# A change to a kernel

A Trainium2 kernel in Tile for eight cores. Each change is traced through the code before it is run; then its result is given, and at the end why.

## The inputs

From the reference program:

~~~python
kernel_name = 'mk_decoder_preln_d1_seqx_r4_003765'
~~~

The reference program's inputs, by name, type and shape, before any split over the cores:

~~~text
x: bfloat16 [4, 1024, 256]
ctx_2048: bfloat16 [4, 64, 512]
L0_attn_w_qkva: bfloat16 [256, 768]
L0_attn_gamma: bfloat16 [256]
L0_xattn_Wq: bfloat16 [256, 1024]
L0_xattn_Wkv: bfloat16 [512, 2048]
L0_xattn_null_kv: bfloat16 [2, 64]
L0_xattn_Wout: bfloat16 [1024, 256]
L0_xattn_ln_scale: bfloat16 [256]
L0_xattn_ln_bias: bfloat16 [256]
L0_ffn_w_gate: bfloat16 [1024, 256]
L0_ffn_w_up: bfloat16 [1024, 256]
L0_ffn_w_down: bfloat16 [256, 1024]
~~~

## The kernel

This version passes the check below. Parts that the changes do not touch are left out, as marked.

~~~python
import concourse.bass as bass
import concourse.tile as tile
from concourse import mybir
from concourse.libnrt import PhysicalAddress, get_dma_mask_from_physical, logical_to_physical_core_id
ALU = mybir.AluOpType
ACTF = mybir.ActivationFunctionType
AX = mybir.AxisListType
ET = mybir.EngineType
BF = mybir.dt.bfloat16
F32 = mybir.dt.float32
F16 = mybir.dt.float16
ALL = ("core_a", "core_b", "hbm")
MAGIC = 12582912.0
def input_shard_spec():
    return {
        "x": (("core_a", "core_b"), None, None),
        "L0_xattn_Wq": (None, ALL),
        "L0_xattn_Wout": (ALL, None),
        "L0_ffn_w_gate": (ALL, None),
        "L0_ffn_w_up": (ALL, None),
        "L0_ffn_w_down": (None, ALL),
    }
def _peers(arm):
    base = arm.logical - arm.logical % 8
    def to(rank):
        ph = logical_to_physical_core_id(base + rank, arm.pa.node_id)
        pa = PhysicalAddress.from_phys(ph, node_id=arm.pa.node_id)
        mask = get_dma_mask_from_physical(arm.pa.phys, ph)
        return dict(pid=pa.pnc, routing_id=pa.rid, dma_engine_mask=mask)
    def frm(rank):
        ph = logical_to_physical_core_id(base + rank, arm.pa.node_id)
        return bin(get_dma_mask_from_physical(ph, arm.pa.phys)).count("1")
    return arm.logical % 8, to, frm
SIM_SAFE = 75.0
Q4_FLOOR = 1e-5 * (1e-5 ** 0.5)
def kernel(tc, ins, outs):
    nc = tc.nc
    V, S, G, T = nc.vector, nc.scalar, nc.gpsimd, nc.tensor
    x = ins["x"]
    def AP(k):
        t = ins[k]
        return t[tuple(slice(None) for _ in t.shape)]
    out = outs[0]
    GROUP = [list(range(8))]
# ... lines 45 to 48 left out
    ):
        def big(name, dt=F32, shape=None):
            return pp.tile(shape or [128, 1024], dt, name=name, tag="big", bufs=2)
        def sm(name, dt=F32, shape=None):
            return pp.tile(shape or [128, 512], dt, name=name, tag="sm", bufs=4)
        def ct(name, shape, dt):
            return cp.tile(shape, dt, name=name)
# ... lines 56 to 58 left out
        S.dma_start(out=xt[:, 4:8], in_=xsrc[:, 4:8])
# ... lines 60 to 81 left out
        wf = ct("wf", [128, 3, 256], BF)
# ... lines 83 to 88 left out
        xo = ct("xo", [128, 4, 256], BF)
        nc.sync.dma_start(out=xo[:], in_=x[0, bass.ds(half * 512, 512)].rearrange("(t p) d -> p t d", p=128))
        lnsb = ct("lnsb", [128, 256], BF)
        lnbb = ct("lnbb", [128, 256], BF)
# ... lines 93 to 99 left out
        ident = ct("ident", [128, 128], BF)
        G.affine_select(out=ident[:], in_=onesb[:], pattern=[[-1, 128]], compare_op=ALU.is_equal, fill=0.0, base=0, channel_multiplier=1)
        eps5 = ct("eps5", [128, 1], F32)
        V.memset(eps5[:], 1e-5)
        nh = ct("nh", [128, 1], F32)
        V.memset(nh[:], -0.5)
        wst = ct("wst", [128, 4], F32)
        m1536 = ct("m1536", [128, 1], F32)
# ... lines 108 to 118 left out
        idenh = ct("idenh", [128, 128], F16)
        G.tensor_copy(idenh[:], ident[:])
        hsel = ct("hsel", [128, 8, 16], BF)
        G.memset(hsel[:], 0.0)
        for R in range(8):
            G.memset(hsel[0:64, R, 2 * R:2 * R + 1], 1.0)
            G.memset(hsel[64:128, R, 2 * R + 1:2 * R + 2], 1.0)
        esel = ct("esel", [16, 8, 128], BF)
        def warm(n, where=None):
            pwm = (where or big)("pwm", F32, [128, 512])
            for _ in range(n):
                T.matmul(pwm[:], lhsT=wrm[:, 0:128], rhs=wrm[:], start=True, stop=True)
        yT = ct("yT", [128, 2, 512], BF)
        av = ct("av", [128, 8, 520], BF)
        wsg = ct("wsg", [128, 8, 4], F32)
        nbg = ct("nbg", [128, 8, 1], F32)
        nst = ct("nst", [128, 1], F32)
        fw = ct("fw", [128, 8, 768], BF)
# ... lines 137 to 141 left out
        ) as cc:
# ... lines 143 to 156 left out
            tv = ct("tv", [128, 8], F32)
            def proj(hf, g):
                d = sm("pqkv%d" % g)
                for c in range(2):
                    T.matmul(d[:], lhsT=wg[:, c, g], rhs=xnT[:, hf, c], start=(c == 0), stop=(c == 1))
                return d
            ALLE = {ET.PE, ET.Activation, ET.DVE, ET.Pool}
            with tc.manual_schedule(engines=ALLE):
# ... lines 165 to 169 left out
                sts = {t: wp.tile([128, 6], F32, name="st1", bufs=6) for t in (0, 1, 2, 4, 5, 6)}
# ... lines 171 to 201 left out
                def kvmm(g):
                    for c in range(4):
                        T.matmul(pk[:, g], lhsT=wkv[:, c, g], rhs=ctxT[:, c], start=(c == 0), stop=(c == 3))
                def kvev(g, dst, scl):
                    for h2 in range(2):
                        ps_ = slice(h2 * 64, h2 * 64 + 64)
                        S.activation(dst[ps_, :, h2, :], pk[ps_, g].rearrange("p (b k) -> p b k", b=4), ACTF.Copy, scale=scl)
                pxs = [sm("px", BF, [128, 2, 512]) for _ in range(2)]
                def xn1(tt):
                    hf, t = tt // 4, tt % 4
                    xn = wp.tile([128, 256], BF, name="xn", bufs=8)
                    V.tensor_scalar(xn[:], xt[:, tt], mv1[:, tt, 0:1], r1[:, tt:tt + 1], ALU.subtract, ALU.mult)
                    for c in range(2):
                        T.transpose(pxs[hf][:, c, t * 128:(t + 1) * 128], xn[:, c * 128:(c + 1) * 128], ident[:])
                kvmm(0)
                for tt in range(4):
# ... lines 218 to 229 left out
                a0 = proj(0, 2)
                S.activation(a_s[:, 0], a0[:], ACTF.Sigmoid)
                kv0 = proj(0, 1)
                for tt in range(5, 8):
                    xn1(tt)
                V.tensor_copy(xnT[:, 1], pxs[1][:])
                V.tensor_tensor_scan(sc[:, 0], a_s[:, 0], kv0[:], 0.0, ALU.mult, ALU.add)
                a1 = proj(1, 2)
                S.activation(a_s[:, 1], a1[:], ACTF.Sigmoid)
# ... lines 239 to 271 left out
                pes = [sm("pe", BF, [16, 4, 128]) for _ in range(2)]
                for g in range(2):
                    for i in range(4):
                        T.transpose(pes[g][:, i], hsel[:, g * 4 + i], ident[:])
                    V.tensor_copy(esel[:, g * 4:g * 4 + 4], pes[g][:])
                cc.wait_inc(s_y, n_y.pop(), acquire=[yT[:]])
                warm(2)
                S.preload_act_table_set("natural_log_exp_and_others")
# ... lines 280 to 289 left out
                def norm2(u):
                    px2 = sm("px2", BF, [128, 2, 256])
                    for i in range(2):
                        t = 2 * u + i
                        x2n = wp.tile([128, 256], BF, name="x2n")
                        V.tensor_scalar(x2n[:], x2[:, t], mv2[:, t, 0:1], r2[:, t:t + 1], ALU.subtract, ALU.mult)
                        for c in range(2):
                            T.transpose(px2[:, c, i * 128:(i + 1) * 128], x2n[:, c * 128:(c + 1) * 128], ident[:])
                    S.copy(x2T[:, :, u * 256:(u + 1) * 256], px2[:])
                def sums():
                    wsp = sm("wsp", F32, [128, 4])
                    T.matmul(wsp[:], lhsT=ones[:], rhs=wsum[:], start=True, stop=True)
                    V.tensor_copy(wst[:], wsp[:])
                    return cc.remote_dma_broadcast_einops(wsg[:], wst[:], remote_sem=s_ws, repeat="R p f -> S p R f")
                def bound():
                    S.activation(sqA[:], snd[:, :, 0, 0:256].rearrange("p b (c j) -> p c b j", c=2), ACTF.Square)
                    S.activation(sqN[:].rearrange("p c h -> p (c h)"), snd[:, 0, 0, 512:516], ACTF.Square)
                def bound2():
                    pnrm = sm("pnrm", F32, [128, 512])
                    for c in range(2):
                        T.matmul(pnrm[:], lhsT=onesb[:], rhs=sqA[:, c].rearrange("p b j -> p (b j)"), start=(c == 0), stop=(c == 1))
                    pnr2 = sm("pnr2", F32, [128, 2])
                    for c in range(2):
                        T.matmul(pnr2[:], lhsT=onesb[:], rhs=sqN[:, c], start=(c == 0), stop=(c == 1))
                    n3 = ct("n3", [128, 3], F32)
                    V.tensor_copy(n3[:, 1:3], pnr2[:])
                    V.tensor_reduce(n3[:, 0:1], pnrm[:], axis=AX.X, op=ALU.max)
                    V.tensor_reduce(nst[:], n3[:], axis=AX.X, op=ALU.max)
                    return cc.remote_dma_broadcast_einops(nbg[:], nst[:], remote_sem=s_nb, repeat="R p f -> S p R f")
# ... lines 319 to 327 left out
                lvs = [wp.tile([128, 2], F32, name="lv2") for _ in range(2)]
                def stats2(u):
                    s2s = [wp.tile([128, 6], F32, name="st2") for _ in range(2)]
                    for i in range(2):
                        V.bn_stats(s2s[i][:], x2[:, 2 * u + i])
                    for i in range(2):
                        V.bn_aggr(mv2[:, 2 * u + i], s2s[i][:])
                    us = slice(2 * u, 2 * u + 2)
                    S.activation(lvs[u][:], mv2[:, us, 1], ACTF.Ln, bias=eps5[:])
                    S.activation(r2[:, us], lvs[u][:], ACTF.Exp, scale=-0.5)
                V.tensor_tensor(x2[:, 0:2], pys[0][:], xo[:, 0:2], ALU.add)
                n_ws = sums()
                stats2(0)
                bound()
                V.tensor_tensor(x2[:, 2:4], pys[1][:], xo[:, 2:4], ALU.add)
                norm2(0)
                cc.wait_inc(s_av, n_av, acquire=[av[:]])
                P = ct("P", [128, 8, 512], BF)
                H = [slice(0, 256), slice(256, 512)]
                def sims(u, R4):
                    pst = big("pst", F32, [128, 4, 256])
                    for i in range(4):
                        R = R4 * 4 + i
                        for c in range(2):
                            T.matmul(pst[:, i], lhsT=av[:, R, c * 128:(c + 1) * 128], rhs=x2T[:, c, H[u]], start=(c == 0), stop=(c == 1))
                    S.activation(P[:, R4 * 4:R4 * 4 + 4, H[u]], pst[:], ACTF.Exp)
                stats2(1)
                sims(0, 0)
                norm2(1)
                n_nb = bound2()
                sims(0, 1)
                for t in range(4):
                    G.tensor_tensor(x2b[:, t], x2[:, t], lnbb[:], ALU.add)
                cc.wait_inc(s_ws, n_ws, acquire=[wsg[:]])
                cc.wait_inc(s_nb, n_nb, acquire=[nbg[:]])
                anul = ct("anul", [128, 2, 16], BF)
                for c in range(2):
                    V.tensor_copy(anul[:, c].rearrange("p (r n) -> p r n", r=8), av[:, :, 512 + 2 * c:514 + 2 * c])
                nsel = ct("nsel", [128, 2, 16], BF)
                for o in range(2):
                    V.tensor_copy(nsel[:, o].rearrange("p (r n) -> p r n", r=8), av[:, :, 516 + 2 * o:518 + 2 * o])
                nbad = ct("nbad", [128, 1], F32)
                V.tensor_reduce(nbad[:], nbg[:].rearrange("p r f -> p f r"), axis=AX.X, op=ALU.max)
                wmean = ct("wmean", [128, 3], F32)
                V.tensor_reduce(wmean[:], wsg[:, :, 0:3].rearrange("p r f -> p f r"), axis=AX.X, op=ALU.add)
                bad = ct("bad", [128, 1], mybir.dt.int32)
                V.tensor_scalar(bad[:], nbad[:], (SIM_SAFE / 16.0) ** 2, None, ALU.is_gt)
                V.tensor_scalar(wmean[:], wmean[:], 1.0 / 262144.0, 1e-5, ALU.mult, ALU.max)
                wsc = ct("wsc", [128, 3], F32)
                V.reciprocal(wsc[:], wmean[:])
                th = ct("th", [128, 3, 256], F16)
                tb = ct("tb", [128, 3, 256], BF)
                for m in range(3):
                    V.tensor_scalar(th[:, m], wf[:, m], wsc[:, m:m + 1], 1536.0, ALU.mult, ALU.add)
                V.tensor_scalar(th[:], th[:], -1536.0, 1.0, ALU.add, ALU.min)
                V.tensor_scalar(tb[:], th[:], -1.0, None, ALU.max)
                Pn = ct("Pn", [16, 512], BF)
                vwn = ct("vwn", [16, 256], BF)
                sims(1, 0)
                sims(1, 1)
                for u in range(2):
                    pnt = sm("pnt", F32, [16, 256])
                    for c in range(2):
                        T.matmul(pnt[:], lhsT=anul[:, c], rhs=x2T[:, c, H[u]], start=(c == 0), stop=(c == 1))
                    S.activation(Pn[:, H[u]], pnt[:], ACTF.Exp)
                pvn = sm("pvn", BF, [16, 256])
                for o in range(2):
                    T.transpose(pvn[:, o * 128:(o + 1) * 128], nsel[:, o], ident[:])
                V.tensor_copy(vwn[:], pvn[:])
                with tc.If(nc.values_load(bad[0:1, 0:1], engines=[ET.PE, ET.DVE, ET.Activation], min_val=0, max_val=1) != 0, preferred_fallthrough_block=False):
                    mT = ct("mT", [16, 512], BF)
                    pmT = sm("pmT", BF, [16, 512])
                    for t in range(4):
                        ps = big("ps")
                        pn = sm("pn", F32, [128, 16])
                        for c in range(2):
                            lt = x2T[:, c, t * 128:(t + 1) * 128]
                            for q in range(2):
                                T.matmul(ps[:, q * 512:(q + 1) * 512], lhsT=lt, rhs=av[:, q * 4:q * 4 + 4, c * 128:(c + 1) * 128], start=(c == 0), stop=(c == 1))
                            T.matmul(pn[:], lhsT=lt, rhs=anul[:, c], start=(c == 0), stop=(c == 1))
                        nmx = wp.tile([128, 16], F32, name="nmx")
                        V.tensor_reduce(nmx[:], ps[:].rearrange("p (h k) -> p h k", h=16), axis=AX.X, op=ALU.max, negate=True)
                        nmb = wp.tile([128, 16], BF, name="nmb")
                        V.scalar_tensor_tensor(nmb[:], pn[:], -1.0, nmx[:], ALU.mult, ALU.min)
                        T.transpose(pmT[:, t * 128:(t + 1) * 128], nmb[:], ident[:])
                    V.tensor_copy(mT[:], pmT[:])
                    for u in range(2):
                        us = slice(u * 256, (u + 1) * 256)
                        pnt = sm("pnt2", F32, [16, 256])
                        for c in range(2):
                            T.matmul(pnt[:], lhsT=anul[:, c], rhs=x2T[:, c, us], start=(c == 0), stop=False)
                        T.matmul(pnt[:], lhsT=ident[0:16, 0:16], rhs=mT[:, us], start=False, stop=True)
                        S.activation(Pn[:, us], pnt[:], ACTF.Exp)
                        for R4 in range(2):
                            pst = big("pst2", F32, [128, 4, 256])
                            for i in range(4):
                                R = R4 * 4 + i
                                for c in range(2):
                                    T.matmul(pst[:, i], lhsT=av[:, R, c * 128:(c + 1) * 128], rhs=x2T[:, c, us], start=(c == 0), stop=False)
                                T.matmul(pst[:, i], lhsT=esel[:, R], rhs=mT[:, us], start=False, stop=True)
                            S.activation(P[:, R4 * 4:R4 * 4 + 4, us], pst[:], ACTF.Exp)
                rT = ct("rT", [16, 512], BF)
                def denom(u):
                    pz = sm("pz", F32, [16, 256])
                    for R in range(8):
                        T.matmul(pz[:], lhsT=hsel[:, R], rhs=P[:, R, H[u]], start=(R == 0), stop=False)
                    T.matmul(pz[:], lhsT=ident[0:16, 0:16], rhs=Pn[:, H[u]], start=False, stop=True)
                    lz = wp.tile([16, 256], F32, name="lz")
                    S.activation(lz[:], pz[:], ACTF.Ln)
                    S.activation(rT[:, H[u]], lz[:], ACTF.Exp, scale=-1.0)
                def bcast(u, R4):
                    pb = big("pb", F32, [128, 4, 256])
                    for i in range(4):
                        T.matmul(pb[:, i], lhsT=esel[:, R4 * 4 + i], rhs=rT[:, H[u]], start=True, stop=True)
                    V.tensor_tensor(P[:, R4 * 4:R4 * 4 + 4, H[u]], P[:, R4 * 4:R4 * 4 + 4, H[u]], pb[:], ALU.mult)
                denom(0)
                denom(1)
                S.preload_act_table_set("silu_and_others")
                fsnd = ct("fsnd", [128, 768], BF)
                pt = sm("pt", BF, [128, 768])
                for m in range(3):
                    for c in range(2):
                        T.transpose(pt[:, (m * 2 + c) * 128:(m * 2 + c + 1) * 128], tb[:, m, c * 128:(c + 1) * 128], ident[:])
                V.tensor_copy(fsnd[:], pt[:])
                n_fw = cc.remote_dma_broadcast_einops(fw[:], fsnd[:], remote_sem=s_fw, repeat="R p f -> S p R f")
                cc.wait_inc(s_fw, n_fw, acquire=[fw[:]])
                V.tensor_tensor(Pn[:, H[0]], Pn[:, H[0]], rT[:, H[0]], ALU.mult)
                bcast(0, 0)
                bcast(0, 1)
                bcast(1, 0)
                warm(2, sm)
                x3 = ct("x3", [128, 4, 256], F32)
                res = ct("res", [128, 4, 256], BF)
                gu = ct("gu", [128, 4, 2], F32)
                gd = ct("gd", [128, 4, 1], F32)
                fl = ct("fl", [128, 4, 1], F32)
                xiT = ct("xiT", [128, 2, 512], BF)
                ssq = ct("ssq", [128, 4], F32)
                r3 = ct("r3", [128, 4], F32)
                sx = ct("sx", [128, 4], F32)
                nm = ct("nm", [128, 4], F32)
                mx = ct("mx", [128, 4], F32)
                s1 = ct("s1", [128, 4], F32)
                vs = ct("vs", [128, 4], F32)
                r4 = ct("r4", [128, 4], F32)
                am = ct("am", [128, 4], F32)
                pos = {}
                def oproj(u):
                    po = sm("po", F32, [128, 2, 256])
                    pos[u] = po
                    for i in range(2):
                        t = 2 * u + i
                        tsl = slice(t * 128, (t + 1) * 128)
                        for R in range(8):
                            T.matmul(po[:, i], lhsT=P[:, R, tsl], rhs=av[:, R, 256:512], start=(R == 0), stop=False)
                        T.matmul(po[:, i], lhsT=Pn[:, tsl], rhs=vwn[:], start=False, stop=True)
                def ln3(u):
                    us = slice(2 * u, 2 * u + 2)
                    for i in range(2):
                        jk = wp.tile([128, 256], BF, name="jk")
                        S.activation(jk[:], pos[u][:, i], ACTF.Square, accum_out=ssq[:, 2 * u + i:2 * u + i + 1])
                    G.tensor_scalar(ssq[:, us], ssq[:, us], 1.0 / 256.0, 1e-6, ALU.mult, ALU.add)
                    G.tensor_tensor(r3[:, us], ssq[:, us], nh[:].to_broadcast([128, 2]), ALU.pow)
                    t1s = [wp.tile([128, 256], F32, name="t1") for _ in range(2)]
                    for i in range(2):
                        t = 2 * u + i
                        V.scalar_tensor_tensor(t1s[i][:], pos[u][:, i], r3[:, t:t + 1], lnsb[:], ALU.mult, ALU.mult)
                    for i in range(2):
                        t = 2 * u + i
                        V.tensor_tensor_reduce(x3[:, t], t1s[i][:], x2b[:, t], 1.0, 0.0, ALU.add, ALU.add, sx[:, t:t + 1])
                    V.tensor_scalar(nm[:, us], sx[:, us], -1.0 / 256.0, None, ALU.mult)
                xcs = {}
                def centre(u):
                    xc = wp.tile([128, 2, 256], F32, name="xc")
                    xcs[u] = xc
                    for i in range(2):
                        S.activation(xc[:, i], x3[:, 2 * u + i], ACTF.Identity, bias=nm[:, 2 * u + i:2 * u + i + 1])
                def sqx(u):
                    us = slice(2 * u, 2 * u + 2)
                    for i in range(2):
                        t = 2 * u + i
                        jk = wp.tile([128, 256], BF, name="jk")
                        S.activation(jk[:], xcs[u][:, i], ACTF.Square, accum_out=vs[:, t:t + 1])
                    G.tensor_scalar(vs[:, us], vs[:, us], 1.0 / 256.0, 1e-5, ALU.mult, ALU.add)
                    G.tensor_tensor(r4[:, us], vs[:, us], nh[:].to_broadcast([128, 2]), ALU.pow)
                    G.tensor_tensor(am[:, us], mx[:, us], r4[:, us], ALU.mult)
                xis = {}
                def quant(u):
                    us = slice(2 * u, 2 * u + 2)
                    V.tensor_reduce(mx[:, us], xcs[u][:], axis=AX.X, op=ALU.max, apply_absolute_value=True)
                    V.tensor_scalar(s1[:, us], mx[:, us], 1.0 / 127.0, Q4_FLOOR / 127.0, ALU.mult, ALU.max)
                    V.reciprocal(s1[:, us], s1[:, us])
                    for i in range(2):
                        xi = wp.tile([128, 256], F16, name="xi", bufs=4)
                        V.tensor_scalar(xi[:], xcs[u][:, i], s1[:, 2 * u + i:2 * u + i + 1], 1536.0, ALU.mult, ALU.add)
                        xis[2 * u + i] = xi
                def scales(u):
                    us = slice(2 * u, 2 * u + 2)
                    V.tensor_scalar(am[:, us], am[:, us], 1e-5, 1.0 / 127.0, ALU.max, ALU.mult)
                    for i in range(2):
                        t = 2 * u + i
                        V.tensor_scalar(gu[:, t], wmean[:, 0:2], am[:, t:t + 1], None, ALU.mult)
                    V.reciprocal(fl[:, us], gu[:, us, 1:2])
                    V.tensor_scalar(fl[:, us], fl[:, us], 1e-5 / 127.0, None, ALU.mult)
                    V.tensor_scalar(gd[:, us], gu[:, us, 1:2], wmean[:, 2:3], None, ALU.mult)
                def xit(u):
                    pxi = sm("pxi", F16, [128, 2, 256])
                    for i in range(2):
                        for c in range(2):
                            T.transpose(pxi[:, c, i * 128:(i + 1) * 128], xis[2 * u + i][:, c * 128:(c + 1) * 128], idenh[:])
                    S.activation(xiT[:, :, H[u]], pxi[:], ACTF.Identity, bias=m1536[:])
                hs, ss, his, hiTs, pgs, pus, sgs = {}, {}, {}, {}, {}, {}, {}
                def proj_mm(t, m):
                    dst = big("pgu")
                    (pgs, pus)[m][t] = dst
                    for q in range(2):
                        for c in range(2):
                            o0 = m * 256 + c * 128
                            T.matmul(dst[:, q * 512:(q + 1) * 512], lhsT=xiT[:, c, t * 128:(t + 1) * 128], rhs=fw[:, q * 4:q * 4 + 4, o0:o0 + 128], start=(c == 0), stop=(c == 1))
                def silu(t):
                    sg = wp.tile([128, 1024], F32, name="sg")
                    sgs[t] = sg
                    S.activation(sg[:], pgs[t][:], ACTF.Silu, scale=gu[:, t, 0:1])
                def hmul(t):
                    h = wp.tile([128, 1024], F32, name="h", bufs=3)
                    hs[t] = h
                    V.tensor_tensor(h[:], sgs[t][:], pus[t][:], ALU.mult)
                    hm = wp.tile([128, 1], F32, name="hm")
                    V.tensor_reduce(hm[:], h[:], axis=AX.X, op=ALU.max, apply_absolute_value=True)
                    si = wp.tile([128, 1], F32, name="si", bufs=4)
                    V.tensor_scalar(si[:], hm[:], 1.0 / 127.0, fl[:, t], ALU.mult, ALU.max)
                    s2 = wp.tile([128, 1], F32, name="s2", bufs=4)
                    V.reciprocal(s2[:], si[:])
                    dq = wp.tile([128, 1], F32, name="dq", bufs=4)
                    V.tensor_scalar(dq[:], si[:], gd[:, t], None, ALU.mult)
                    ss[t] = (s2, dq)
                def quant_h(t):
                    hi = wp.tile([128, 1024], F16, name="hi")
                    his[t] = hi
                    S.activation(hi[:], hs[t][:], ACTF.Copy, scale=ss[t][0][:], bias=1536.0)
                phs = {}
                def trans_h(t):
                    ph = sm("ph", F16, [128, 8, 128])
                    phs[t] = ph
                    for R in range(8):
                        T.transpose(ph[:, R], his[t][:, R * 128:(R + 1) * 128], idenh[:])
                def evac_h(t):
                    hiT = wp.tile([128, 8, 128], BF, name="hiT")
                    hiTs[t] = hiT
                    S.activation(hiT[:], phs[t][:], ACTF.Identity, bias=m1536[:])
                def down(t):
                    pd = sm("pd", F32, [128, 256])
                    for R in range(8):
                        T.matmul(pd[:], lhsT=hiTs[t][:, R], rhs=fw[:, R, 512:768], start=(R == 0), stop=(R == 7))
                    pds[t] = pd
                def resid(t):
                    V.scalar_tensor_tensor(res[:, t], pds[t][:], ss[t][1][:], x3[:, t], ALU.mult, ALU.add)
                pds = {}
                oproj(0)
                bcast(1, 1)
                V.tensor_tensor(Pn[:, H[1]], Pn[:, H[1]], rT[:, H[1]], ALU.mult)
                oproj(1)
                ln3(0)
                centre(0)
                quant(0)
                sqx(0)
                xit(0)
                ln3(1)
                scales(0)
                proj_mm(0, 0)
                proj_mm(0, 1)
                centre(1)
                silu(0)
                quant(1)
                xit(1)
                sqx(1)
                hmul(0)
                scales(1)
                proj_mm(1, 0)
# ... lines 607 to 609 left out
                hmul(1)
                proj_mm(2, 0)
                trans_h(0)
                silu(2)
# ... lines 614 to 638 left out
            for arm in tc.SwitchCoreId([ET.Pool, ET.SP], n=128):
# ... lines 640 to 643 left out
                else:
                    cc.wait_entry_barrier(synchronizes=[])
                    for t in range(4):
                        nc.sync.dma_start(out=ov[:, t, 0], in_=res[:, t])
                        cc.wait_inc(s_fin[t], sum(frm(r) for r in range(1, 8)), acquire=[fin[:, t]])
                        nc.sync.dma_start(out=ov[:, t, 1:8], in_=fin[:, t, 1:8])
~~~

## The check

Each version is built for the chip and then run in the instruction-level simulator with its race detector on. The run must end, and the outputs must be finite and agree with the reference within bounds. A version can fail by a data race, a semaphore race, a deadlock, NaN or inf, wrong values, a read of memory that it has not written, or a refusal by the build. The simulator fills memory that was never written with NaN and refuses most reads of bytes that still belong to an earlier tile. Tile gives a tile its slot at its first write; tiles of one tag take their slots in the order in which the code first writes them, while other ready work may be reordered; a deadlock over slots is found when the kernel is built.

## Change 1, to the kernel above

~~~diff
--- before.py
+++ after.py
@@ -213,6 +213,9 @@
                     V.tensor_scalar(xn[:], xt[:, tt], mv1[:, tt, 0:1], r1[:, tt:tt + 1], ALU.subtract, ALU.mult)
                     for c in range(2):
                         T.transpose(pxs[hf][:, c, t * 128:(t + 1) * 128], xn[:, c * 128:(c + 1) * 128], ident[:])
+                pes = big("pe", BF, [16, 8, 128])
+                for i in range(8):
+                    T.transpose(pes[:, i], hsel[:, i], ident[:])
                 kvmm(0)
                 for tt in range(4):
                     xn1(tt)
@@ -229,9 +232,10 @@
                     G.tensor_copy(nkb[ps_, 1, h2:h2 + 1], nkv[ps_, 1:2])
                 a0 = proj(0, 2)
                 S.activation(a_s[:, 0], a0[:], ACTF.Sigmoid)
-                kv0 = proj(0, 1)
                 for tt in range(5, 8):
                     xn1(tt)
+                kv0 = proj(0, 1)
+                V.tensor_copy(esel[:], pes[:])
                 V.tensor_copy(xnT[:, 1], pxs[1][:])
                 V.tensor_tensor_scan(sc[:, 0], a_s[:, 0], kv0[:], 0.0, ALU.mult, ALU.add)
                 a1 = proj(1, 2)
@@ -269,11 +273,6 @@
                 n_av = cc.remote_dma_broadcast_einops(
                     av[:], snd[:].rearrange("p b h f -> p (b h) f"), remote_sem=s_av, rearrange="R p S f -> S p R f"
                 )
-                pes = [sm("pe", BF, [16, 4, 128]) for _ in range(2)]
-                for g in range(2):
-                    for i in range(4):
-                        T.transpose(pes[g][:, i], hsel[:, g * 4 + i], ident[:])
-                    V.tensor_copy(esel[:, g * 4:g * 4 + 4], pes[g][:])
                 cc.wait_inc(s_y, n_y.pop(), acquire=[yT[:]])
                 warm(2)
                 S.preload_act_table_set("natural_log_exp_and_others")
@@ -335,14 +334,14 @@
                     us = slice(2 * u, 2 * u + 2)
                     S.activation(lvs[u][:], mv2[:, us, 1], ACTF.Ln, bias=eps5[:])
                     S.activation(r2[:, us], lvs[u][:], ACTF.Exp, scale=-0.5)
-                V.tensor_tensor(x2[:, 0:2], pys[0][:], xo[:, 0:2], ALU.add)
-                n_ws = sums()
-                stats2(0)
-                bound()
-                V.tensor_tensor(x2[:, 2:4], pys[1][:], xo[:, 2:4], ALU.add)
-                norm2(0)
-                cc.wait_inc(s_av, n_av, acquire=[av[:]])
                 P = ct("P", [128, 8, 512], BF)
+                Pn = ct("Pn", [16, 512], BF)
+                rT = ct("rT", [16, 512], BF)
+                vwn = ct("vwn", [16, 256], BF)
+                anul = ct("anul", [128, 2, 16], BF)
+                nsel = ct("nsel", [128, 2, 16], BF)
+                bad = ct("bad", [128, 1], mybir.dt.int32)
+                mT = ct("mT", [16, 512], BF)
                 H = [slice(0, 256), slice(256, 512)]
                 def sims(u, R4):
                     pst = big("pst", F32, [128, 4, 256])
@@ -350,28 +349,78 @@
                         R = R4 * 4 + i
                         for c in range(2):
                             T.matmul(pst[:, i], lhsT=av[:, R, c * 128:(c + 1) * 128], rhs=x2T[:, c, H[u]], start=(c == 0), stop=(c == 1))
+                    return pst
+                def exps(u, R4, pst):
                     S.activation(P[:, R4 * 4:R4 * 4 + 4, H[u]], pst[:], ACTF.Exp)
+                def nulls(u):
+                    pnt = sm("pnt", F32, [16, 256])
+                    for c in range(2):
+                        T.matmul(pnt[:], lhsT=anul[:, c], rhs=x2T[:, c, H[u]], start=(c == 0), stop=(c == 1))
+                    S.activation(Pn[:, H[u]], pnt[:], ACTF.Exp)
+                def denom(u, ps=None):
+                    pz = sm("pz", F32, [16, 256]) if ps is None else ps[0:16, 0:256]
+                    for R in range(8):
+                        T.matmul(pz[:], lhsT=hsel[:, R], rhs=P[:, R, H[u]], start=(R == 0), stop=False)
+                    T.matmul(pz[:], lhsT=ident[0:16, 0:16], rhs=Pn[:, H[u]], start=False, stop=True)
+                    lz = wp.tile([16, 256], F32, name="lz")
+                    S.activation(lz[:], pz[:], ACTF.Ln)
+                    S.activation(rT[:, H[u]], lz[:], ACTF.Exp, scale=-1.0)
+                def fallback(u, cond):
+                    with tc.If(cond, preferred_fallthrough_block=False):
+                        pmT = sm("pmT", BF, [16, 256])
+                        f1 = sm("f1", F32, [128, 512])
+                        f2 = big("f2", F32, [128, 1024])
+                        for i in range(2):
+                            t = 2 * u + i
+                            nmx = wp.tile([128, 16], F32, name="nmx")
+                            for c in range(2):
+                                T.matmul(f1[:, 0:16], lhsT=x2T[:, c, t * 128:(t + 1) * 128], rhs=anul[:, c], start=(c == 0), stop=(c == 1))
+                            for q in range(2):
+                                for c in range(2):
+                                    T.matmul(f2[:, q * 512:(q + 1) * 512], lhsT=x2T[:, c, t * 128:(t + 1) * 128], rhs=av[:, q * 4:q * 4 + 4, c * 128:(c + 1) * 128], start=(c == 0), stop=(c == 1))
+                            V.tensor_reduce(nmx[:], f2[:].rearrange("p (h k) -> p h k", h=16), axis=AX.X, op=ALU.max, negate=True)
+                            nmb = wp.tile([128, 16], BF, name="nmb")
+                            V.scalar_tensor_tensor(nmb[:], f1[:, 0:16], -1.0, nmx[:], ALU.mult, ALU.min)
+                            T.transpose(pmT[:, i * 128:(i + 1) * 128], nmb[:], ident[:])
+                        V.tensor_copy(mT[:, H[u]], pmT[:])
+                        for c in range(2):
+                            T.matmul(f1[0:16, 0:256], lhsT=anul[:, c], rhs=x2T[:, c, H[u]], start=(c == 0), stop=False)
+                        T.matmul(f1[0:16, 0:256], lhsT=ident[0:16, 0:16], rhs=mT[:, H[u]], start=False, stop=True)
+                        S.activation(Pn[:, H[u]], f1[0:16, 0:256], ACTF.Exp)
+                        for R4 in range(2):
+                            for i in range(4):
+                                R = R4 * 4 + i
+                                d = f2[:, i * 256:(i + 1) * 256]
+                                for c in range(2):
+                                    T.matmul(d, lhsT=av[:, R, c * 128:(c + 1) * 128], rhs=x2T[:, c, H[u]], start=(c == 0), stop=False)
+                                T.matmul(d, lhsT=esel[:, R], rhs=mT[:, H[u]], start=False, stop=True)
+                            S.activation(P[:, R4 * 4:R4 * 4 + 4, H[u]], f2[:].rearrange("p (r t) -> p r t", r=4), ACTF.Exp)
+                        denom(u, f1)
+                V.tensor_tensor(x2[:, 0:2], pys[0][:], xo[:, 0:2], ALU.add)
+                stats2(0)
+                V.tensor_tensor(x2[:, 2:4], pys[1][:], xo[:, 2:4], ALU.add)
+                norm2(0)
+                cc.wait_inc(s_av, n_av, acquire=[av[:]])
+                pA0 = sims(0, 0)
                 stats2(1)
-                sims(0, 0)
+                bound()
+                n_ws = sums()
+                for c in range(2):
+                    V.tensor_copy(anul[:, c].rearrange("p (r n) -> p r n", r=8), av[:, :, 512 + 2 * c:514 + 2 * c])
                 norm2(1)
+                exps(0, 0, pA0)
+                pA1 = sims(0, 1)
                 n_nb = bound2()
-                sims(0, 1)
+                nulls(0)
+                exps(0, 1, pA1)
+                for o in range(2):
+                    V.tensor_copy(nsel[:, o].rearrange("p (r n) -> p r n", r=8), av[:, :, 516 + 2 * o:518 + 2 * o])
+                cc.wait_inc(s_ws, n_ws, acquire=[wsg[:]])
+                cc.wait_inc(s_nb, n_nb, acquire=[nbg[:]])
                 for t in range(4):
                     G.tensor_tensor(x2b[:, t], x2[:, t], lnbb[:], ALU.add)
-                cc.wait_inc(s_ws, n_ws, acquire=[wsg[:]])
-                cc.wait_inc(s_nb, n_nb, acquire=[nbg[:]])
-                anul = ct("anul", [128, 2, 16], BF)
-                for c in range(2):
-                    V.tensor_copy(anul[:, c].rearrange("p (r n) -> p r n", r=8), av[:, :, 512 + 2 * c:514 + 2 * c])
-                nsel = ct("nsel", [128, 2, 16], BF)
-                for o in range(2):
-                    V.tensor_copy(nsel[:, o].rearrange("p (r n) -> p r n", r=8), av[:, :, 516 + 2 * o:518 + 2 * o])
-                nbad = ct("nbad", [128, 1], F32)
-                V.tensor_reduce(nbad[:], nbg[:].rearrange("p r f -> p f r"), axis=AX.X, op=ALU.max)
                 wmean = ct("wmean", [128, 3], F32)
                 V.tensor_reduce(wmean[:], wsg[:, :, 0:3].rearrange("p r f -> p f r"), axis=AX.X, op=ALU.add)
-                bad = ct("bad", [128, 1], mybir.dt.int32)
-                V.tensor_scalar(bad[:], nbad[:], (SIM_SAFE / 16.0) ** 2, None, ALU.is_gt)
                 V.tensor_scalar(wmean[:], wmean[:], 1.0 / 262144.0, 1e-5, ALU.mult, ALU.max)
                 wsc = ct("wsc", [128, 3], F32)
                 V.reciprocal(wsc[:], wmean[:])
@@ -379,163 +428,90 @@
                 tb = ct("tb", [128, 3, 256], BF)
                 for m in range(3):
                     V.tensor_scalar(th[:, m], wf[:, m], wsc[:, m:m + 1], 1536.0, ALU.mult, ALU.add)
+                nbad = ct("nbad", [128, 1], F32)
+                V.tensor_reduce(nbad[:], nbg[:].rearrange("p r f -> p f r"), axis=AX.X, op=ALU.max)
                 V.tensor_scalar(th[:], th[:], -1536.0, 1.0, ALU.add, ALU.min)
+                V.tensor_scalar(bad[:], nbad[:], (SIM_SAFE / 16.0) ** 2, None, ALU.is_gt)
                 V.tensor_scalar(tb[:], th[:], -1.0, None, ALU.max)
-                Pn = ct("Pn", [16, 512], BF)
-                vwn = ct("vwn", [16, 256], BF)
-                sims(1, 0)
-                sims(1, 1)
-                for u in range(2):
-                    pnt = sm("pnt", F32, [16, 256])
-                    for c in range(2):
-                        T.matmul(pnt[:], lhsT=anul[:, c], rhs=x2T[:, c, H[u]], start=(c == 0), stop=(c == 1))
-                    S.activation(Pn[:, H[u]], pnt[:], ACTF.Exp)
+                pB0 = sims(1, 0)
+                exps(1, 0, pB0)
                 pvn = sm("pvn", BF, [16, 256])
                 for o in range(2):
                     T.transpose(pvn[:, o * 128:(o + 1) * 128], nsel[:, o], ident[:])
                 V.tensor_copy(vwn[:], pvn[:])
-                with tc.If(nc.values_load(bad[0:1, 0:1], engines=[ET.PE, ET.DVE, ET.Activation], min_val=0, max_val=1) != 0, preferred_fallthrough_block=False):
-                    mT = ct("mT", [16, 512], BF)
-                    pmT = sm("pmT", BF, [16, 512])
-                    for t in range(4):
-                        ps = big("ps")
-                        pn = sm("pn", F32, [128, 16])
-                        for c in range(2):
-                            lt = x2T[:, c, t * 128:(t + 1) * 128]
-                            for q in range(2):
-                                T.matmul(ps[:, q * 512:(q + 1) * 512], lhsT=lt, rhs=av[:, q * 4:q * 4 + 4, c * 128:(c + 1) * 128], start=(c == 0), stop=(c == 1))
-                            T.matmul(pn[:], lhsT=lt, rhs=anul[:, c], start=(c == 0), stop=(c == 1))
-                        nmx = wp.tile([128, 16], F32, name="nmx")
-                        V.tensor_reduce(nmx[:], ps[:].rearrange("p (h k) -> p h k", h=16), axis=AX.X, op=ALU.max, negate=True)
-                        nmb = wp.tile([128, 16], BF, name="nmb")
-                        V.scalar_tensor_tensor(nmb[:], pn[:], -1.0, nmx[:], ALU.mult, ALU.min)
-                        T.transpose(pmT[:, t * 128:(t + 1) * 128], nmb[:], ident[:])
-                    V.tensor_copy(mT[:], pmT[:])
-                    for u in range(2):
-                        us = slice(u * 256, (u + 1) * 256)
-                        pnt = sm("pnt2", F32, [16, 256])
-                        for c in range(2):
-                            T.matmul(pnt[:], lhsT=anul[:, c], rhs=x2T[:, c, us], start=(c == 0), stop=False)
-                        T.matmul(pnt[:], lhsT=ident[0:16, 0:16], rhs=mT[:, us], start=False, stop=True)
-                        S.activation(Pn[:, us], pnt[:], ACTF.Exp)
-                        for R4 in range(2):
-                            pst = big("pst2", F32, [128, 4, 256])
-                            for i in range(4):
-                                R = R4 * 4 + i
-                                for c in range(2):
-                                    T.matmul(pst[:, i], lhsT=av[:, R, c * 128:(c + 1) * 128], rhs=x2T[:, c, us], start=(c == 0), stop=False)
-                                T.matmul(pst[:, i], lhsT=esel[:, R], rhs=mT[:, us], start=False, stop=True)
-                            S.activation(P[:, R4 * 4:R4 * 4 + 4, us], pst[:], ACTF.Exp)
-                rT = ct("rT", [16, 512], BF)
-                def denom(u):
-                    pz = sm("pz", F32, [16, 256])
-                    for R in range(8):
-                        T.matmul(pz[:], lhsT=hsel[:, R], rhs=P[:, R, H[u]], start=(R == 0), stop=False)
-                    T.matmul(pz[:], lhsT=ident[0:16, 0:16], rhs=Pn[:, H[u]], start=False, stop=True)
-                    lz = wp.tile([16, 256], F32, name="lz")
-                    S.activation(lz[:], pz[:], ACTF.Ln)
-                    S.activation(rT[:, H[u]], lz[:], ACTF.Exp, scale=-1.0)
-                def bcast(u, R4):
-                    pb = big("pb", F32, [128, 4, 256])
-                    for i in range(4):
-                        T.matmul(pb[:, i], lhsT=esel[:, R4 * 4 + i], rhs=rT[:, H[u]], start=True, stop=True)
-                    V.tensor_tensor(P[:, R4 * 4:R4 * 4 + 4, H[u]], P[:, R4 * 4:R4 * 4 + 4, H[u]], pb[:], ALU.mult)
                 denom(0)
-                denom(1)
-                S.preload_act_table_set("silu_and_others")
+                pB1 = sims(1, 1)
+                nulls(1)
                 fsnd = ct("fsnd", [128, 768], BF)
                 pt = sm("pt", BF, [128, 768])
                 for m in range(3):
                     for c in range(2):
                         T.transpose(pt[:, (m * 2 + c) * 128:(m * 2 + c + 1) * 128], tb[:, m, c * 128:(c + 1) * 128], ident[:])
+                exps(1, 1, pB1)
                 V.tensor_copy(fsnd[:], pt[:])
                 n_fw = cc.remote_dma_broadcast_einops(fw[:], fsnd[:], remote_sem=s_fw, repeat="R p f -> S p R f")
-                cc.wait_inc(s_fw, n_fw, acquire=[fw[:]])
-                V.tensor_tensor(Pn[:, H[0]], Pn[:, H[0]], rT[:, H[0]], ALU.mult)
-                bcast(0, 0)
-                bcast(0, 1)
-                bcast(1, 0)
-                warm(2, sm)
+                cond = nc.values_load(bad[0:1, 0:1], engines=[ET.PE, ET.DVE, ET.Activation], min_val=0, max_val=1) != 0
+                fallback(0, cond)
                 x3 = ct("x3", [128, 4, 256], F32)
                 res = ct("res", [128, 4, 256], BF)
                 gu = ct("gu", [128, 4, 2], F32)
                 gd = ct("gd", [128, 4, 1], F32)
                 fl = ct("fl", [128, 4, 1], F32)
-                xiT = ct("xiT", [128, 2, 512], BF)
-                ssq = ct("ssq", [128, 4], F32)
-                r3 = ct("r3", [128, 4], F32)
-                sx = ct("sx", [128, 4], F32)
-                nm = ct("nm", [128, 4], F32)
-                mx = ct("mx", [128, 4], F32)
-                s1 = ct("s1", [128, 4], F32)
-                vs = ct("vs", [128, 4], F32)
-                r4 = ct("r4", [128, 4], F32)
-                am = ct("am", [128, 4], F32)
-                pos = {}
-                def oproj(u):
-                    po = sm("po", F32, [128, 2, 256])
-                    pos[u] = po
-                    for i in range(2):
-                        t = 2 * u + i
-                        tsl = slice(t * 128, (t + 1) * 128)
-                        for R in range(8):
-                            T.matmul(po[:, i], lhsT=P[:, R, tsl], rhs=av[:, R, 256:512], start=(R == 0), stop=False)
-                        T.matmul(po[:, i], lhsT=Pn[:, tsl], rhs=vwn[:], start=False, stop=True)
-                def ln3(u):
-                    us = slice(2 * u, 2 * u + 2)
-                    for i in range(2):
-                        jk = wp.tile([128, 256], BF, name="jk")
-                        S.activation(jk[:], pos[u][:, i], ACTF.Square, accum_out=ssq[:, 2 * u + i:2 * u + i + 1])
-                    G.tensor_scalar(ssq[:, us], ssq[:, us], 1.0 / 256.0, 1e-6, ALU.mult, ALU.add)
-                    G.tensor_tensor(r3[:, us], ssq[:, us], nh[:].to_broadcast([128, 2]), ALU.pow)
-                    t1s = [wp.tile([128, 256], F32, name="t1") for _ in range(2)]
-                    for i in range(2):
-                        t = 2 * u + i
-                        V.scalar_tensor_tensor(t1s[i][:], pos[u][:, i], r3[:, t:t + 1], lnsb[:], ALU.mult, ALU.mult)
-                    for i in range(2):
-                        t = 2 * u + i
-                        V.tensor_tensor_reduce(x3[:, t], t1s[i][:], x2b[:, t], 1.0, 0.0, ALU.add, ALU.add, sx[:, t:t + 1])
-                    V.tensor_scalar(nm[:, us], sx[:, us], -1.0 / 256.0, None, ALU.mult)
-                xcs = {}
-                def centre(u):
-                    xc = wp.tile([128, 2, 256], F32, name="xc")
-                    xcs[u] = xc
-                    for i in range(2):
-                        S.activation(xc[:, i], x3[:, 2 * u + i], ACTF.Identity, bias=nm[:, 2 * u + i:2 * u + i + 1])
-                def sqx(u):
-                    us = slice(2 * u, 2 * u + 2)
-                    for i in range(2):
-                        t = 2 * u + i
-                        jk = wp.tile([128, 256], BF, name="jk")
-                        S.activation(jk[:], xcs[u][:, i], ACTF.Square, accum_out=vs[:, t:t + 1])
-                    G.tensor_scalar(vs[:, us], vs[:, us], 1.0 / 256.0, 1e-5, ALU.mult, ALU.add)
-                    G.tensor_tensor(r4[:, us], vs[:, us], nh[:].to_broadcast([128, 2]), ALU.pow)
-                    G.tensor_tensor(am[:, us], mx[:, us], r4[:, us], ALU.mult)
-                xis = {}
-                def quant(u):
-                    us = slice(2 * u, 2 * u + 2)
-                    V.tensor_reduce(mx[:, us], xcs[u][:], axis=AX.X, op=ALU.max, apply_absolute_value=True)
-                    V.tensor_scalar(s1[:, us], mx[:, us], 1.0 / 127.0, Q4_FLOOR / 127.0, ALU.mult, ALU.max)
-                    V.reciprocal(s1[:, us], s1[:, us])
-                    for i in range(2):
-                        xi = wp.tile([128, 256], F16, name="xi", bufs=4)
-                        V.tensor_scalar(xi[:], xcs[u][:, i], s1[:, 2 * u + i:2 * u + i + 1], 1536.0, ALU.mult, ALU.add)
-                        xis[2 * u + i] = xi
-                def scales(u):
-                    us = slice(2 * u, 2 * u + 2)
-                    V.tensor_scalar(am[:, us], am[:, us], 1e-5, 1.0 / 127.0, ALU.max, ALU.mult)
-                    for i in range(2):
-                        t = 2 * u + i
-                        V.tensor_scalar(gu[:, t], wmean[:, 0:2], am[:, t:t + 1], None, ALU.mult)
-                    V.reciprocal(fl[:, us], gu[:, us, 1:2])
-                    V.tensor_scalar(fl[:, us], fl[:, us], 1e-5 / 127.0, None, ALU.mult)
-                    V.tensor_scalar(gd[:, us], gu[:, us, 1:2], wmean[:, 2:3], None, ALU.mult)
-                def xit(u):
-                    pxi = sm("pxi", F16, [128, 2, 256])
-                    for i in range(2):
-                        for c in range(2):
-                            T.transpose(pxi[:, c, i * 128:(i + 1) * 128], xis[2 * u + i][:, c * 128:(c + 1) * 128], idenh[:])
-                    S.activation(xiT[:, :, H[u]], pxi[:], ACTF.Identity, bias=m1536[:])
+                xiT = ct("xiT", [128, 4, 2, 128], BF)
+                c4 = {k: ct(k, [128, 4], F32) for k in ("ssq", "r3", "sx", "nm", "mx", "s1", "vs", "r4", "am")}
+                one = ct("none", [128, 1], F32)
+                G.memset(one[:], -1.0)
+                pos, xcs, xis = {}, {}, {}
+                def bcast(t):
+                    tsl = slice(t * 128, (t + 1) * 128)
+                    pb = big("pb", F32, [128, 8, 128])
+                    for R in range(8):
+                        T.matmul(pb[:, R], lhsT=esel[:, R], rhs=rT[:, tsl], start=True, stop=True)
+                    V.tensor_tensor(P[:, :, tsl], P[:, :, tsl], pb[:], ALU.mult)
+                def oproj(t):
+                    po = sm("po", F32, [128, 256])
+                    pos[t] = po
+                    tsl = slice(t * 128, (t + 1) * 128)
+                    for R in range(8):
+                        T.matmul(po[:], lhsT=P[:, R, tsl], rhs=av[:, R, 256:512], start=(R == 0), stop=False)
+                    T.matmul(po[:], lhsT=Pn[:, tsl], rhs=vwn[:], start=False, stop=True)
+                def sl(k, t):
+                    return c4[k][:, t:t + 1]
+                def ln3a(t):
+                    jk = wp.tile([128, 256], BF, name="jk")
+                    S.activation(jk[:], pos[t][:], ACTF.Square, accum_out=sl("ssq", t))
+                    G.tensor_scalar(sl("ssq", t), sl("ssq", t), 1.0 / 256.0, 1e-6, ALU.mult, ALU.add)
+                    G.tensor_tensor(sl("r3", t), sl("ssq", t), nh[:], ALU.pow)
+                def ln3b(t):
+                    t1 = wp.tile([128, 256], F32, name="t1")
+                    V.scalar_tensor_tensor(t1[:], pos[t][:], sl("r3", t), lnsb[:], ALU.mult, ALU.mult)
+                    V.tensor_tensor_reduce(x3[:, t], t1[:], x2b[:, t], 1.0, 0.0, ALU.add, ALU.add, sl("sx", t))
+                    V.tensor_scalar(sl("nm", t), sl("sx", t), -1.0 / 256.0, None, ALU.mult)
+                    xc = wp.tile([128, 256], F32, name="xc", bufs=3)
+                    xcs[t] = xc
+                    S.activation(xc[:], x3[:, t], ACTF.Identity, bias=sl("nm", t))
+                def quant(t):
+                    V.tensor_reduce(sl("mx", t), xcs[t][:], axis=AX.X, op=ALU.max, apply_absolute_value=True)
+                    V.tensor_scalar(sl("s1", t), sl("mx", t), 1.0 / 127.0, Q4_FLOOR / 127.0, ALU.mult, ALU.max)
+                    V.reciprocal(sl("s1", t), sl("s1", t))
+                    xi = wp.tile([128, 256], F16, name="xi", bufs=4)
+                    V.tensor_scalar(xi[:], xcs[t][:], sl("s1", t), 1536.0, ALU.mult, ALU.add)
+                    xis[t] = xi
+                def sqx(t):
+                    jk = wp.tile([128, 256], BF, name="jk")
+                    S.activation(jk[:], xcs[t][:], ACTF.Square, accum_out=sl("vs", t))
+                    G.tensor_scalar(sl("vs", t), sl("vs", t), 1.0 / 256.0, 1e-5, ALU.mult, ALU.add)
+                    G.tensor_tensor(sl("r4", t), sl("vs", t), nh[:], ALU.pow)
+                    V.tensor_scalar(sl("am", t), sl("mx", t), sl("r4", t), 1e-5, ALU.mult, ALU.max)
+                    V.tensor_scalar(gu[:, t], wmean[:, 0:2], sl("am", t), 1.0 / 127.0, ALU.mult, ALU.mult)
+                    G.tensor_scalar(gd[:, t], gu[:, t, 1:2], wmean[:, 2:3], None, ALU.mult)
+                    G.tensor_scalar(fl[:, t], gu[:, t, 1:2], 127.0 / 1e-5, None, ALU.mult)
+                    G.tensor_tensor(fl[:, t], fl[:, t], one[:], ALU.pow)
+                def xit(t):
+                    pxi = sm("pxi", F16, [128, 2, 128])
+                    for c in range(2):
+                        T.transpose(pxi[:, c], xis[t][:, c * 128:(c + 1) * 128], idenh[:])
+                    S.activation(xiT[:, t], pxi[:], ACTF.Identity, bias=m1536[:])
                 hs, ss, his, hiTs, pgs, pus, sgs = {}, {}, {}, {}, {}, {}, {}
                 def proj_mm(t, m):
                     dst = big("pgu")
@@ -543,7 +519,7 @@
                     for q in range(2):
                         for c in range(2):
                             o0 = m * 256 + c * 128
-                            T.matmul(dst[:, q * 512:(q + 1) * 512], lhsT=xiT[:, c, t * 128:(t + 1) * 128], rhs=fw[:, q * 4:q * 4 + 4, o0:o0 + 128], start=(c == 0), stop=(c == 1))
+                            T.matmul(dst[:, q * 512:(q + 1) * 512], lhsT=xiT[:, t, c], rhs=fw[:, q * 4:q * 4 + 4, o0:o0 + 128], start=(c == 0), stop=(c == 1))
                 def silu(t):
                     sg = wp.tile([128, 1024], F32, name="sg")
                     sgs[t] = sg
@@ -583,33 +559,51 @@
                 def resid(t):
                     V.scalar_tensor_tensor(res[:, t], pds[t][:], ss[t][1][:], x3[:, t], ALU.mult, ALU.add)
                 pds = {}
+                V.tensor_tensor(Pn[:, H[0]], Pn[:, H[0]], rT[:, H[0]], ALU.mult)
+                bcast(0)
+                bcast(1)
+                denom(1)
                 oproj(0)
-                bcast(1, 1)
+                ln3a(0)
+                fallback(1, cond)
+                S.preload_act_table_set("silu_and_others")
+                bcast(2)
                 V.tensor_tensor(Pn[:, H[1]], Pn[:, H[1]], rT[:, H[1]], ALU.mult)
+                ln3b(0)
                 oproj(1)
-                ln3(0)
-                centre(0)
+                ln3a(1)
+                bcast(3)
                 quant(0)
+                oproj(2)
+                ln3b(1)
+                ln3a(2)
                 sqx(0)
+                oproj(3)
                 xit(0)
-                ln3(1)
-                scales(0)
+                quant(1)
+                ln3a(3)
+                cc.wait_inc(s_fw, n_fw, acquire=[fw[:]])
                 proj_mm(0, 0)
-                proj_mm(0, 1)
-                centre(1)
-                silu(0)
-                quant(1)
                 xit(1)
                 sqx(1)
+                ln3b(2)
+                proj_mm(0, 1)
+                silu(0)
+                proj_mm(1, 0)
+                quant(2)
                 hmul(0)
-                scales(1)
-                proj_mm(1, 0)
+                ln3b(3)
+                xit(2)
+                sqx(2)
                 silu(1)
                 quant_h(0)
                 proj_mm(1, 1)
+                quant(3)
                 hmul(1)
                 proj_mm(2, 0)
                 trans_h(0)
+                xit(3)
+                sqx(3)
                 silu(2)
                 evac_h(0)
                 proj_mm(2, 1)
~~~

### Trace

1. Hunks, in the diff's order.
- `pes` becomes one `big` tile, BF [16, 8, 128], transposed before `kvmm(0)`.
- `kv0 = proj(0, 1)` moves after `xn1(5..7)`, and one copy fills `esel`. The two `sm` tiles `pe` go.
- `P, Pn, rT, vwn, anul, nsel, bad, mT` are declared earlier.
- `sims` splits into `sims`/`exps`; `nulls`, `denom(u, ps)` and `fallback(u, cond)` appear.
- `sums()` and `bound()` move after the `s_av` wait; the `anul` and `nsel` copies move up and the `x2b` adds move down.
- The single `tc.If` becomes two, one per half, on a shared `cond`.
- The `s_fw` wait moves from after the send to before `proj_mm(0, 0)`; `warm(2, sm)` is dropped.
- The tail goes from halves to single `t`: `po` [128, 256], `xc` bufs=3, `xiT` [128, 4, 2, 128], and `gd`/`fl` on GpSimd with a new -1.0 column `one`.

2. `pes`. `T.transpose(pes[:, i], hsel[:, i], ident[:])` gives [16, 128] BF, 256 B each; eight make 2048 B, one bank inside a two-bank slot. `hsel` is fully written by `G.memset(hsel[:], 0.0)` and the per-R memsets, and `ident` by `affine_select`, all printed earlier. Every unit-step even run is written in aligned pairs, as the Trainium skill's PSUM page requires of two-byte transposes. `V.tensor_copy(esel[:], pes[:])` writes all eight R groups before `bcast` or the fallback reads them.

3. Can `pes` jam the `big` tag? It holds one of two slots until the `esel` copy. That copy follows only `xn1` and hidden Vector work. `xn` has bufs=8, so `xn1(5..7)` needs no PE release. `pk` would take the other slot if it is a `big` tile. Lines 218 to 229 and `pk`'s allocation are left out, so a further `big` tile there cannot be excluded. The printed lines show no cycle.

4. `kv0` after `xn1(5..7)`. Its `sm` tile is first written later, while `pxs[1]` and `a0` are live. The scan reads `kv0` afterwards, and `a1` comes after that. The set of live tiles is no larger than before.

5. Scores stage. PE order: `norm2(0)` transposes, `pA0`, `wsp`, `norm2(1)` transposes, `pA1`, `pnrm`, `pnr2`, `pnt`. `big` holds `pA0`, then `pA1`, with `exps(0,0)` freeing the first; `pB0` and `pB1` follow. ACT order: `stats2(1)`, `bound`, the `norm2(1)` copy, `exps(0,0)`, `nulls(0)`, `exps(0,1)`. The `norm2(1)` copy waits for PE transposes, which wait for Vector's `x2n` and ACT's `r2`, both earlier. `anul` is copied after `cc.wait_inc(s_av, ...)` and before `nulls(0)`. `sqA` is written by `bound()` before `bound2()` reads it. No cycle.

6. Could sending `wst` after the `s_av` wait hang the cores? Each core sends `av` first (`n_av = ...` precedes the wait), and `n_ws` and `n_nb` are both sent before `cc.wait_inc(s_ws, ...)`. No send depends on a later wait. Each semaphore keeps its own count and destination, so no other increment can stand in.

7. `denom(0)` reads `P` H[0] (`exps(0,0)`, `exps(0,1)`) and `Pn` H[0] (`nulls(0)`), all written before. `denom(1)` sits after `exps(1,1)` and `nulls(1)`. `vwn` is written before `oproj`. Good.

8. The fallback. `f1` is one bank, `f2` two, `pmT` 512 B. Is any accumulation group broken by a `start` in the same bank? Trip i=0: the `f1[:, 0:16]` group completes; `f2` runs q=0 then q=1, each in its own bank. Later, `d` for i=0..3 puts two groups per bank, but each finishes before the next starts, and a start clears bits, not data. `denom(u, f1)` starts after `Pn` has been evacuated; Tile orders the reuse. `pz[:]` there slices an access pattern, as `xsrc[:, 4:8]` appears to do elsewhere.

9. Does the second If see already scaled data? `bcast(0)` and `bcast(1)` touch columns 0 to 255 only; `fallback(1)` rewrites H[1], and `bcast(2)`, `bcast(3)` and the second `Pn` multiply follow. `fallback(0)` precedes the first `Pn` multiply. Each half is scaled once, after its possible rewrite. `mT` halves are written and read within their own branch. All branch instructions are on PE, DVE and ACT, the engines in `values_load`.

10. Slots across `fallback(1)`: `po0` is live, plus `pmT` and `f1`: three of four `sm`. The two `pb` tiles are consumed by Vector multiplies written before, so `f2` fits.

11. ACT tables. `denom(1)` and the second branch use Ln and Exp; `ln3a(0)` uses Square, as `bound()` did under the same set. `silu_and_others` is preloaded after `fallback(1)`, and later ACT work is Square, Identity, Copy and Silu. No Exp or Ln is printed after it.

12. Tail `sm` slots. First writes: `po0`, `po1`, `po2`, `po3`, `pxi0`, `pxi1`, `pxi2`. `po0` is freed by `ln3b(0)`, before `quant(0)`; so at `pxi0` the live set is `po1..po3` plus `pxi0`, four. `ln3b(1)` precedes `xit(1)`, leaving `po2`, `po3`, `pxi1`. `ln3b(2)` and `ln3b(3)` precede `xit(2)`. `ph` then shares with `pxi3`; fits.

13. Tail `big` slots: `pb` for t=0..3, each consumed by its Vector multiply, then `pgu`. `proj_mm(1,0)` needs `silu(0)`, written before it; `proj_mm(1,1)` needs `hmul(0)`; `proj_mm(2,0)` needs `silu(1)`. Vector reaches `hmul(0)` after `quant(2)`, which needs only `xc(2)` from `ln3b(2)`. On ACT, `xit(3)` evacuation waits for PE past `trans_h(0)`, which needs `quant_h(0)`, earlier on ACT. No cycle.

14. `xc` bufs=3: `xc3` reuses `xc0` after `quant(0)` and `sqx(0)`, both written before `ln3b(3)`. Fine.

15. Arithmetic. Old `am` was max(mx·r4, 1e-5)/127; now the 1/127 sits in `gu`, giving the same product. `gd` = gu·wmean[2]. `fl` = (gu·127/1e-5)^-1, the old 1e-5/127/gu. The smallest product is about 1e-5, so the power is finite. `one` is memset first; `pow` on GpSimd is already used with `nh`. All these operands are SBUF. `quant(t)` writes `mx` before each `sqx(t)`.

16. `xiT[:, t]` is [128, 2, 128] and matches `pxi`; `lhsT=xiT[:, t, c]` reads feature chunk c of tile t, the old content reindexed.

17. `fw` is acquired before `proj_mm(0, 0)`, its first printed reader. If that wait sits on GpSimd, what precedes it there is `ln3a(3)` and `sqx(0)`, which do not need `fw`.

18. SBUF: `xc` falls from [128, 2, 256] tiles to three of 1 KiB, `one` adds one column, the rest is redeclared. No growth worth a sum.

19. Weighing: no fault is found in the printed lines. The riskiest new access is the long-held `pes` in `big`, closed by `V.tensor_copy(esel[:], pes[:])`, which waits on nothing later; what remains is the unseen lines there and the pair of Ifs with live PSUM. A pass is forecast.

Verdict before the run: it passes the check (chance of passing: 77 in 100).

### Result

The version passed the check.

## Why change 1 passed

A near version deadlocked:

~~~text
concourse.bass_interp.DeadlockException: Deadlock detected!
Tile pn_994 (needed by I-991, BassTileConditionalBlock from kernel.py::369) is waiting for a slot of tag 'sm' of pool 'psum' (bufs=4); only 1 of that tag's slots is held (by po_977), but this control-flow block can't start until as many are free as its body uses.
If the tiles on a line above must be live at the same time, raise bufs= for their tag or give some of them another tag.
Core 0, ins I-1066, InstLoadActFuncSet from kernel.py::570 deadlocked waiting for instruction I-991, BassTileConditionalBlock from kernel.py::369 to start in instruction I-1066
[cut]
~~~

From that version to this one:

~~~diff
--- before.py
+++ after.py
@@ -358,6 +358,6 @@
                         T.matmul(pnt[:], lhsT=anul[:, c], rhs=x2T[:, c, H[u]], start=(c == 0), stop=(c == 1))
                     S.activation(Pn[:, H[u]], pnt[:], ACTF.Exp)
-                def denom(u):
-                    pz = sm("pz", F32, [16, 256])
+                def denom(u, ps=None):
+                    pz = sm("pz", F32, [16, 256]) if ps is None else ps[0:16, 0:256]
                     for R in range(8):
                         T.matmul(pz[:], lhsT=hsel[:, R], rhs=P[:, R, H[u]], start=(R == 0), stop=False)
@@ -369,33 +369,32 @@
                     with tc.If(cond, preferred_fallthrough_block=False):
                         pmT = sm("pmT", BF, [16, 256])
+                        f1 = sm("f1", F32, [128, 512])
+                        f2 = big("f2", F32, [128, 1024])
                         for i in range(2):
                             t = 2 * u + i
-                            ps = big("ps")
-                            pn = sm("pn", F32, [128, 16])
+                            nmx = wp.tile([128, 16], F32, name="nmx")
                             for c in range(2):
-                                lt = x2T[:, c, t * 128:(t + 1) * 128]
-                                for q in range(2):
-                                    T.matmul(ps[:, q * 512:(q + 1) * 512], lhsT=lt, rhs=av[:, q * 4:q * 4 + 4, c * 128:(c + 1) * 128], start=(c == 0), stop=(c == 1))
-                                T.matmul(pn[:], lhsT=lt, rhs=anul[:, c], start=(c == 0), stop=(c == 1))
-                            nmx = wp.tile([128, 16], F32, name="nmx")
-                            V.tensor_reduce(nmx[:], ps[:].rearrange("p (h k) -> p h k", h=16), axis=AX.X, op=ALU.max, negate=True)
+                                T.matmul(f1[:, 0:16], lhsT=x2T[:, c, t * 128:(t + 1) * 128], rhs=anul[:, c], start=(c == 0), stop=(c == 1))
+                            for q in range(2):
+                                for c in range(2):
+                                    T.matmul(f2[:, q * 512:(q + 1) * 512], lhsT=x2T[:, c, t * 128:(t + 1) * 128], rhs=av[:, q * 4:q * 4 + 4, c * 128:(c + 1) * 128], start=(c == 0), stop=(c == 1))
+                            V.tensor_reduce(nmx[:], f2[:].rearrange("p (h k) -> p h k", h=16), axis=AX.X, op=ALU.max, negate=True)
                             nmb = wp.tile([128, 16], BF, name="nmb")
-                            V.scalar_tensor_tensor(nmb[:], pn[:], -1.0, nmx[:], ALU.mult, ALU.min)
+                            V.scalar_tensor_tensor(nmb[:], f1[:, 0:16], -1.0, nmx[:], ALU.mult, ALU.min)
                             T.transpose(pmT[:, i * 128:(i + 1) * 128], nmb[:], ident[:])
                         V.tensor_copy(mT[:, H[u]], pmT[:])
-                        pnt = sm("pnt2", F32, [16, 256])
                         for c in range(2):
-                            T.matmul(pnt[:], lhsT=anul[:, c], rhs=x2T[:, c, H[u]], start=(c == 0), stop=False)
-                        T.matmul(pnt[:], lhsT=ident[0:16, 0:16], rhs=mT[:, H[u]], start=False, stop=True)
-                        S.activation(Pn[:, H[u]], pnt[:], ACTF.Exp)
+                            T.matmul(f1[0:16, 0:256], lhsT=anul[:, c], rhs=x2T[:, c, H[u]], start=(c == 0), stop=False)
+                        T.matmul(f1[0:16, 0:256], lhsT=ident[0:16, 0:16], rhs=mT[:, H[u]], start=False, stop=True)
+                        S.activation(Pn[:, H[u]], f1[0:16, 0:256], ACTF.Exp)
                         for R4 in range(2):
-                            pst = big("pst2", F32, [128, 4, 256])
                             for i in range(4):
                                 R = R4 * 4 + i
+                                d = f2[:, i * 256:(i + 1) * 256]
                                 for c in range(2):
-                                    T.matmul(pst[:, i], lhsT=av[:, R, c * 128:(c + 1) * 128], rhs=x2T[:, c, H[u]], start=(c == 0), stop=False)
-                                T.matmul(pst[:, i], lhsT=esel[:, R], rhs=mT[:, H[u]], start=False, stop=True)
-                            S.activation(P[:, R4 * 4:R4 * 4 + 4, H[u]], pst[:], ACTF.Exp)
-                        denom(u)
+                                    T.matmul(d, lhsT=av[:, R, c * 128:(c + 1) * 128], rhs=x2T[:, c, H[u]], start=(c == 0), stop=False)
+                                T.matmul(d, lhsT=esel[:, R], rhs=mT[:, H[u]], start=False, stop=True)
+                            S.activation(P[:, R4 * 4:R4 * 4 + 4, H[u]], f2[:].rearrange("p (r t) -> p r t", r=4), ACTF.Exp)
+                        denom(u, f1)
                 V.tensor_tensor(x2[:, 0:2], pys[0][:], xo[:, 0:2], ALU.add)
                 stats2(0)
~~~

The deciding place is `fallback(1, cond)`. It is written after `oproj(0)`, whose `po` keeps an `sm` slot until `V.scalar_tensor_tensor(t1[:], pos[t][:], ...)` in `ln3b(0)`, and `ln3b(0)` is written after the block.

The message gives the rule: a control-flow block "can't start until as many are free as its body uses".

In the near version each body first-wrote five `sm` tiles: `pmT`, `pn` twice, `pnt2` and `pz`. Only one of the tag's four slots was held and the three free ones were not enough, so the block needed all four. `po_977` held one, and its last reader came after the block, so block I-991 could not start and `InstLoadActFuncSet` (line 570 there, `S.preload_act_table_set("silu_and_others")`) stuck behind it. The build found the cycle, so nothing was run.

Here `f1 = sm("f1", F32, [128, 512])` serves the null scores, their second pass and, through `denom(u, f1)`, the denominator. The body uses two `sm` slots, `pmT` and `f1`. With `po` that is three of four. `f2` takes one of two `big` slots, after both `pb` tiles have been read by multiplies written earlier.

In the kernel before the change the single `tc.If` came before any `oproj`, so no `po` was held across it.

On a chip. No chip run of this version is shown, and a pass in the simulator leaves that open.

The trace in hindsight. The forecast was right. Step 10 decided it: "`po0` is live, plus `pmT` and `f1`: three of four `sm`", though it does not state that all of the body's slots must be free before the block starts.

Step 12 overcounts, by the written order that it uses, in "at `pxi0` the live set is `po1..po3` plus `pxi0`, four": `ln3b(1)`, the last reader of `po1`, is written before `oproj(3)` and `xit(0)`, so in that order the set is `po2`, `po3`, `pxi0`, three. Four is still a safe upper bound, since PE may reach `xit(0)` before Vector has run `ln3b(1)`, and the step's conclusion stands.

Step 3 rested on left-out lines, and the pass settles its doubt about `big`. Step 17 left open where the `s_fw` wait sits; by default it holds no engine, and later uses of `fw` wait for the count.

To carry over. When an If block is moved to where a PSUM tile is live and its reader comes after the block, count all slots that the body uses per tag, and check that they fit beside the held tile before the block starts.
